# A change to a kernel

A Trainium2 kernel in Tile. Each change is traced through the code before it is run; then its result is given, and at the end why.

## The inputs

From the reference program:

~~~python
kernel_name = 'mk_decoder_postln_d1_seqx_r4_3c0ffb'
~~~

The reference program's inputs, by name, type and shape:

~~~text
x: float32 [16, 512, 256]
ctx_512: float32 [16, 64, 128]
L0_attn_pre_norm_w: float32 [256]
L0_attn_in_proj_w: float32 [768, 256]
L0_attn_short_w: float32 [768, 1, 3]
L0_attn_short_b: float32 [768]
L0_attn_log_poles: float32 [256, 16, 1]
L0_attn_residues: float32 [256, 16]
L0_attn_D_skip: float32 [256]
L0_attn_out_proj_w: float32 [256, 256]
L0_attn_post_norm_w: float32 [256]
L0_attn_l1_w: float32 [672, 256]
L0_attn_l2_w: float32 [672, 256]
L0_attn_l3_w: float32 [256, 672]
L0_xattn_Wk: float32 [256, 256]
L0_xattn_bk: float32 [256]
L0_xattn_Wq: float32 [256, 256]
L0_xattn_bq: float32 [256]
L0_xattn_Wv: float32 [256, 256]
L0_xattn_bv: float32 [256]
L0_xattn_Wck: float32 [128, 256]
L0_xattn_bck: float32 [256]
L0_xattn_Wcq: float32 [256, 256]
L0_xattn_bcq: float32 [256]
L0_xattn_Wcv: float32 [128, 256]
L0_xattn_bcv: float32 [256]
L0_xattn_Wp: float32 [256, 256]
L0_xattn_bp: float32 [256]
L0_ffn_U1: float32 [256, 64]
L0_ffn_V1: float32 [64, 1024]
L0_ffn_b1: float32 [1024]
L0_ffn_U2: float32 [1024, 64]
L0_ffn_V2: float32 [64, 256]
L0_ffn_b2: float32 [256]
~~~

## The kernel

This version passes the check below. Parts that the changes do not touch are left out, as marked.

~~~python
from contextlib import ExitStack
import concourse.bass as bass
import concourse.tile as tile
from concourse import mybir
from concourse._compat import with_exitstack
from concourse.masks import make_identity
F32 = mybir.dt.float32
I32 = mybir.dt.int32
AF = mybir.ActivationFunctionType
ALU = mybir.AluOpType
AX = mybir.AxisListType
PSUM = bass.MemoryType.PSUM
DRAM = bass.MemoryType.DRAM
P = 128
NEG = -1.0e30
HEADS = 16
HD = 16
SLOT = 32
VS = 17
VA = HEADS * VS + SLOT - VS + 1
HOLD = 1
FULL = (P, P)
SLOT_OF = (1, 0, 2, 3)
class Buf:
    def __init__(self, cls):
        self.cls, self.seen, self.left, self.slot, self.t = cls, [], 0, None, None
class View(Buf):
    def __init__(self, cls, shape):
        self.shape, self.tile_ = shape, None
        super().__init__(cls)
    @property
    def t(self):
        return self.shape(self.tile_)
    @t.setter
    def t(self, tile_):
        self.tile_ = tile_
class Op:
    def __init__(self, n, engines, cost, lat, prio, fn):
        self.n, self.engines, self.cost, self.lat, self.prio, self.fn = n, engines, cost, lat, prio, fn
        self.deps, self.users, self.bufs = set(), [], []
        self.ready, self.start, self.end, self.engine = 0.0, None, None, None
        self.tiling, self.urgent = FULL, False
# ... lines 43 to 50 stand in the diff
        o.tiling, o.urgent = tiling, urgent
        self.ops.append(o)
        o.deps.update(after)
        o.bufs.extend(holds)
        for items, writes in ((r, False), (w, True)):
            for item in items:
                b, part = item if isinstance(item, tuple) else (item, None)
                for p2, o2, w2 in b.seen:
                    if (writes or w2) and o2 is not o and (part is None or p2 is None or part == p2):
                        o.deps.add(o2)
                b.seen.append((part, o, writes))
# ... lines 62 to 68 stand in the diff
        if o.urgent or o.tiling == FULL:
            return 0
        return self.HOLD if tiling == FULL else -self.STAY / 2
    def schedule(self):
        import heapq
        for o in self.ops:
            for d in o.deps:
                d.users.append(o)
            for b in o.bufs:
                b.left += 1
        waits = {o: len(o.deps) for o in self.ops}
        free = {c: [(0.0, n) for n in range(len(ts))] for c, ts in self.tiles.items()}
        cand = {e: [] for e in self.ENGINES}
        until = dict.fromkeys(self.ENGINES, 0.0)
        events, left, done = [0.0], len(self.ops), []
        tiling = FULL
# ... lines 85 to 97 left out
        while left:
# ... lines 99 to 102 left out
            for e in self.ENGINES:
# ... lines 104 to 106 left out
                while cand[e]:
# ... lines 108 to 112 left out
                    if chosen is not None and o.prio - self.STAY >= rank:
                        break
                    if o.ready <= now and startable(o, now):
                        rank_ = o.prio + (self.change(o, tiling) if e == "PE" else 0)
                        if chosen is None or rank_ < rank:
                            chosen, rank = o, rank_
                        if e != "PE":
# ... lines 120 to 127 left out
                if e == "PE" and o.tiling != tiling:
                    o.empty = self.EMPTY[tiling[1]]
                    tiling = o.tiling
# ... lines 131 to 133 left out
                o.end = until[e] + o.lat
# ... lines 135 to 147 left out
                for u in o.users:
                    waits[u] -= 1
                    u.ready = max(u.ready, o.end if u.engines == [e] and not o.lat else o.end + self.CROSS)
# ... lines 151 to 153 left out
    def emit(self):
        for o in self.schedule():
            for b in o.bufs:
                b.t = self.tiles[b.cls][b.slot[1]]
            o.fn(o.engine)
@with_exitstack
def decoder_layer(
    ctx: ExitStack,
    tc: tile.TileContext,
    x: bass.AP,
    cross: bass.AP,
    pre_w: bass.AP,
    in_wT: bass.AP,
    conv_w: bass.AP,
    conv_b: bass.AP,
    poles: bass.AP,
    resid: bass.AP,
    skip: bass.AP,
    out_wT: bass.AP,
    post_w: bass.AP,
    l1T: bass.AP,
    l2T: bass.AP,
    l3T: bass.AP,
    wq: bass.AP,
    bq: bass.AP,
    wk: bass.AP,
    bk: bass.AP,
    wv: bass.AP,
    bv: bass.AP,
    wcq: bass.AP,
    bcq: bass.AP,
    wck: bass.AP,
    bck: bass.AP,
    wcv: bass.AP,
    bcv: bass.AP,
    wp: bass.AP,
    bp: bass.AP,
    u1: bass.AP,
    v1: bass.AP,
    b1: bass.AP,
    u2: bass.AP,
    v2: bass.AP,
    b2: bass.AP,
    out: bass.AP,
):
    nc = tc.nc
    B, T, D = x.shape
    TC, CC = cross.shape[1:]
    KD = D // P
    NT = T // P
    NZ = 3 * KD
    NS = poles.shape[2]
# ... lines 206 to 208 left out
    RANK, DFF = v1.shape
    NH = DFF // P
    G = HEADS * SLOT // P
    HPG = HEADS // G
    assert T == 512 and D == 256 and TC == 64 and CC == P and B <= 32 and FE == P // NT
    const = ctx.enter_context(tc.tile_pool(name="const", bufs=1))
    dram = ctx.enter_context(tc.tile_pool(name="dram", bufs=1, space=DRAM))
    ident = const.tile([P, P], F32, name="ident")
    make_identity(nc, ident)
    mask_qk = const.tile([P, P], F32, name="mask_qk")
    nc.gpsimd.memset(mask_qk, 0.0)
    nc.gpsimd.affine_select(
        out=mask_qk, in_=mask_qk, compare_op=ALU.is_ge, fill=NEG, base=0,
        pattern=[[-1, P]], channel_multiplier=1,
# ... lines 223 to 230 stand in the diff
        return [home.tile(shape, F32, name=f"{name}{k}") for k in range(n)]
    def pe(n):
        return 0.005 + 0.00167 * n
    def tiled(n):
        return 0.005 + 0.00167 * n
    def dve(n):
        return 0.16 + n / 960.0
    def act(n, bias=False):
        return 0.18 + n / 1200.0 + (0.12 if bias else 0.0)
    def pool_(n):
        return 0.2 + n / 470.0
    TR = 0.44
    ROWS4, ROWS2, COLS4, COLS2, BOTH = (SLOT, P), (P // 2, P), (P, SLOT), (P, P // 2), (P // 2, SLOT)
    def copy(e, dst, src):
        if e == "DVE":
            nc.vector.tensor_copy(dst, src)
        else:
            nc.scalar.copy(dst, src)
    def rsqrt_op(small, col, scl, eps, prio, cs=slice(0, NT)):
        def fn(e):
            st = small.t[:, cs, :]
            nc.gpsimd.tensor_scalar(st[:, :, 8:9], st[:, :, col : col + 1], scl, eps, ALU.mult, ALU.add)
            nc.gpsimd.tensor_tensor(st[:, :, 8:9], st[:, :, 8:9], mhalf[:, cs].unsqueeze(2), ALU.pow)
        plan.op("POOL", 1.4, fn, prio, r=[small], w=[(small, "r")])
    def rms_ops(x, prio):
        sq, junk = Buf("small"), Buf("junk")
        for c in range(NT):
            plan.op(
                "ACT", act(D) + 0.2,
                lambda e, c=c: nc.scalar.activation(
                    junk.t, x.t[:, c, :], AF.Square, accum_out=sq.t[:, c, 0:1]
                ),
                prio, r=[(x, c)], w=[(sq, c), junk],
# ... lines 264 to 277 stand in the diff
            ps = Buf("mm")
            def tr(e, k=k, ps=ps):
                for c in range(NT):
                    nc.tensor.transpose(ps.t[:, bass.ts(c, P)], view(src.t)[:, c, bass.ts(k, P)], ident)
            plan.op("PE", TR, tr, prio, r=[src], w=[ps])
            plan.op(
                "ACT DVE", (act(T), dve(T)), lambda e, k=k, ps=ps: copy(e, dst.t[:, k, :], ps.t), prio,
                r=[ps], w=[(dst, k)],
            )
        return dst
    R8 = 8
    NR = D // HPG
    with ExitStack() as front:
        fp_ = front.enter_context(tc.tile_pool(name="front", bufs=1))
# ... lines 292 to 304 stand in the diff
        inw = fp_.tile([P, KD, 3 * D], F32, name="inw")
        prew = fp_.tile([P, KD], F32, name="prew")
        cw = fp_.tile([P, NZ, 3], F32, name="cw")
        cb = fp_.tile([P, NZ], F32, name="cb")
        xv = fp_.tile([P, D, NT * B], F32, name="xv")
        lprow = dram.tile([D, NS], F32, name="lprow")
        near = fp_.tile([P, (D + 1) * NS], F32, name="near")
        nc.gpsimd.memset(near[:, D * NS :], 0.0)
# ... lines 313 to 334 stand in the diff
        XV, HPAD, NEAR, INW, CW, LP, W = (Buf("none") for _ in range(7))
        pool["none"] = [None] * 7
        marks = []
        def at_seq(b):
            return marks[b : b + 1] if b >= 0 else ()
        def load_in(dst, src, prio, w, after=()):
            plan.op("SP", 0.4, lambda e: nc.sync.dma_start(out=dst, in_=src), prio, w=w, lat=4.0, after=after)
        def project(b):
            pr = b * 100
            x_ = View("x", lambda t: t.rearrange("p (c d) -> p c d", c=NT))
            plan.op(
                "SP", 0.4,
                lambda e: nc.sync.dma_start(out=x_.t, in_=x[b].rearrange("(c p) d -> p c d", p=P)), pr - 1000,
                w=[x_], lat=4.0, after=at_seq(b - 3),
            )
            if b == 0:
                load_in(prew, pre_w, -900, [(INW, "p")])
                for k in range(KD):
                    load_in(inw[:, k, :], in_wT[bass.ts(k, P), :], -900, [(INW, k)])
                load_in(cw, conv_w, -890, [(CW, 0)])
                load_in(cb, conv_b, -890, [(CW, 1)])
                for k in range(KD):
                    plan.op(
                        "DVE", 0.9,
                        lambda e, k=k: nc.vector.tensor_scalar(
                            inw[:, k, :], inw[:, k, :], prew[:, k : k + 1], None, ALU.mult
                        ),
# ... lines 362 to 368 stand in the diff
            for m in (2, 4, 3, 5, 0, 1):
                ps, t = Buf("mm"), Buf("row")
                def mm(e, m=m, ps=ps):
                    for k in range(KD):
# ... lines 373 to 379 stand in the diff
                        t.t, ps.t, AF.Identity, bias=cb[:, m : m + 1], scale=cw[:, m, 2:3]
                    ),
                    pr + 10, r=[ps, CW], w=[t],
                )
                for lag in (1, 2):
                    plan.op(
                        "DVE", dve(T) + 0.05,
                        lambda e, m=m, lag=lag, ps=ps, t=t: nc.vector.scalar_tensor_tensor(
                            t.t[:, lag:], ps.t[:, 0 : T - lag], cw[:, m, 2 - lag : 3 - lag], t.t[:, lag:],
                            ALU.mult, ALU.add,
                        ),
                        pr + 10, r=[ps], w=[t],
                    )
                zs[m] = t
                if m < KD:
                    plan.op(
                        "SP", 0.4,
                        lambda e, m=m, t=t: nc.sync.dma_start(out=gates[b][:, bass.ts(m, T)], in_=t.t), pr,
                        r=[t], lat=3.0,
                    )
            for k in range(KD):
                plan.op(
                    "POOL", 1.3,
                    lambda e, a=zs[KD + k], c=zs[2 * KD + k]: nc.gpsimd.tensor_tensor(a.t, a.t, c.t, ALU.mult),
                    pr, r=[zs[2 * KD + k]], w=[zs[KD + k]],
                )
            for k in range(KD):
# ... lines 407 to 410 left out
                plan.op("PE", TR, tr, pr, r=[zs[KD + k]], w=[ps])
                plan.op(
                    "ACT DVE", (1.04, 1.04),
                    lambda e, k=k, ps=ps: copy(
                        e, xv[:, bass.ts(k, P), b :: B].rearrange("p d j -> p j d"),
                        ps.t.rearrange("p (j d) -> p j d", j=NT),
                    ),
                    pr, r=[ps], w=[(XV, (b, k))],
                )
        for b in range(B):
            project(b)
        for k, (dst, src) in enumerate(((lp, poles), (rs, resid))):
            load_in(dst[:, :, 0:NS], src, 100 + k, [(LP, k)], at_seq(0))
        load_in(sk, skip, 102, [(LP, 2)], at_seq(0))
        load_in(lprow.rearrange("(k p) n -> p k n", p=P), poles, 110, [(NEAR, "row")], at_seq(1))
        plan.op(
            "SP", 0.4,
            lambda e: nc.sync.dma_start(
                out=near[:, 0 : D * NS],
                in_=lprow.rearrange("d n -> (d n)").unsqueeze(0).to_broadcast([P, D * NS]),
            ),
            110, r=[(NEAR, "row")], w=[(NEAR, n) for n in range(8)], lat=9.0,
        )
        ps = Buf("mm")
        def turn_poles(e, ps=ps):
            for n, src in enumerate((lp, rs)):
                for c in range(HPG):
                    cols = ident.rearrange("p (q c r) -> p q c r", c=HPG, r=R8)[:, :, c, :]
                    for k in range(KD):
                        nc.tensor.matmul(
                            ps.t[bass.ts(c, SLOT), bass.ts(n * KD + k, NR // KD)], src[:, k, :], cols,
                            start=True, stop=True,
                        )
        plan.op("PE", 1.5, turn_poles, 170, r=[LP], w=[ps])
        for n, t in enumerate((lpT, rsT)):
            plan.op(
                "DVE", 0.25, lambda e, n=n, t=t, ps=ps: nc.vector.tensor_copy(t, ps.t[:, bass.ts(n, NR)]), 170,
                r=[ps], w=[(LP, f"T{n}")],
            )
        for k in range(KD):
            h = Buf("h")
            for n in range(NS):
                ee = Buf("e")
                plan.op(
                    "ACT", 0.36,
                    lambda e, k=k, n=n, ee=ee: nc.scalar.activation(
                        ee.t, steps, AF.Exp, scale=lp[:, k, n : n + 1]
                    ),
                    160, r=[(LP, 0)], w=[ee],
# ... lines 460 to 472 stand in the diff
                r=[h], w=[(HPAD, k)], lat=3.0,
            )
        plan.op(
            "SP", 0.4, lambda e: nc.sync.dma_start(out=hpad[D : D + 1, :], in_=zero_row), 160, w=[(HPAD, KD)],
            lat=3.0,
        )
        for n in range(8):
            plan.op(
                "ACT", 0.75,
                lambda e, n=n: nc.scalar.activation(
                    near[:, bass.ts(n, T)], near[:, bass.ts(n, T)], AF.Exp, scale=back
# ... lines 484 to 598 stand in the diff
        parts_ = [0]
        def fetch(dst, src):
            parts_[0] += 1
            n = parts_[0]
            load_in(dst, src, 450, [(W, n)], at_seq(min(2 + n // 4, B - 2)))
        def load(src, shape, name):
            t = weights.tile(shape, F32, name=name)
            fetch(t, src)
            return t
        def rows(src, name):
            return load(src.rearrange("(k p) f -> p k f", p=P), [P, src.shape[0] // P, src.shape[1]], name)
        def heads_in(src, kk, dst):
            flat = Buf("row")
            parts_[0] += 1
            n = parts_[0]
            plan.op(
                "SP", 0.4, lambda e: nc.sync.dma_start(out=flat.t, in_=src[bass.ts(kk, P), :]), 450, w=[flat],
                lat=4.0, after=at_seq(2 + n // 4),
            )
            plan.op(
                "POOL", 0.8,
                lambda e: nc.gpsimd.tensor_copy(
                    dst, flat.t.rearrange("p (h s) -> p h s", s=SLOT)[:, :, 1 : 1 + HD]
# ... lines 622 to 624 left out
        def slotted(parts, k, name):
            t = weights.tile([P, k, HEADS, SLOT], F32, name=name)
            if len(parts) == 1:
                nc.gpsimd.memset(t, 0.0)
            for src, at in parts:
                for kk in range(k):
                    heads_in(src, kk, t[:, kk, :, at : at + HD])
            return t.rearrange("p k h s -> p k (h s)")
        def slotted_bias(parts, name):
            t = weights.tile([P, G], F32, name=name)
            nc.gpsimd.memset(t, 0.0)
            for src, at in parts:
                for r in range(HPG):
                    rows_at = r * SLOT + at
                    fetch(t[rows_at : rows_at + HD, :], src[r * SLOT + 1 : r * SLOT + 1 + HD, :])
# ... lines 640 to 648 left out
        for n in range(2):
            for r in range(HPG):
                at = n * HPG * HD + r * HD
                fetch(bk_s[at : at + HD, :], bk[r * SLOT + 1 : r * SLOT + 1 + HD, n::2])
# ... lines 653 to 660 left out
        for k in range(KD):
            for wt in (w_l1, w_l2):
                plan.op(
                    "POOL", 2.0,
                    lambda e, k=k, wt=wt: nc.gpsimd.tensor_scalar(
                        wt[:, k, :], wt[:, k, :], postw[:, k : k + 1], None, ALU.mult
# ... lines 667 to 673 left out
        for n in range(2):
            half = bass.ts(n, RANK)
# ... lines 676 to 683 left out
        for par in range(2):
# ... lines 685 to 694 left out
        for n, src in enumerate((bv, bcv)):
# ... lines 696 to 702 left out
        bvb, ps = Buf("row"), Buf("mm")
        plan.op(
            "DVE", 0.4,
            lambda e: nc.vector.tensor_copy(
                bvb.t[:, 0 : KD * P].rearrange("p (k n) -> p k n", k=KD),
                bvt[:, 0, :].unsqueeze(2).to_broadcast([P, KD, P]),
# ... lines 709 to 716 left out
        plan.op("PE", 0.9, bias_mm, 900, r=[W, bvb], w=[ps])
        plan.op(
            "DVE", 0.4, lambda e: nc.vector.tensor_tensor(bias_p, ps.t[:, 0:D], bias_p, ALU.add), 900, r=[ps, W]
        )
        ctxT = weights.tile([CC, B * TC], F32, name="ctxT")
        cflat = cross.rearrange("b k c -> (b k) c")
        for n in range(B * TC // P):
            ct, ps_ = Buf("row"), Buf("mm")
            plan.op(
                "SP", 0.4, lambda e, n=n, ct=ct: nc.sync.dma_start(out=ct.t[:, 0:CC], in_=cflat[bass.ts(n, P), :]),
                900, w=[ct], lat=3.0, after=at_seq(4 + n),
            )
            plan.op(
                "PE", 0.15, lambda e, ct=ct, ps_=ps_: nc.tensor.transpose(ps_.t[:, 0:CC], ct.t[:, 0:CC], ident),
                900, r=[ct], w=[ps_],
            )
            plan.op(
                "ACT DVE", (0.3, 0.3), lambda e, n=n, ps_=ps_: copy(e, ctxT[:, bass.ts(n, P)], ps_.t[:, 0:CC]), 900,
# ... lines 735 to 739 left out
    psum = ctx.enter_context(tc.tile_pool(name="ps", bufs=1, space=PSUM, reuse_waits="tile"))
    scale = 1.0 / float(HD) ** 0.5
    pool = {
        "scores": tiles(psum, "scores", 1, [P, HPG, T]),
        "av": tiles(psum, "av", 1, [P, T]),
        "mm": tiles(psum, "mm", 3, [P, T]),
        "xt": tiles(kept, "xt", 5, [P, NT, D]),
        "yt": tiles(kept, "yt", 1, [P, KD, T]),
        "gate": tiles(kept, "gate", 1, [P, KD * T]),
        "y1": tiles(kept, "y1", 1, [P, NT, D]),
        "xT": tiles(kept, "xT", 3, [P, KD, T]),
        "gT": tiles(kept, "gT", 1, [P, NF, T]),
        "gE": tiles(kept, "gE", 1, [P, P]),
        "row": tiles(kept, "row", 6, [P, T]),
        "q": tiles(kept, "q", 11, [P, T]),
        "keys": tiles(kept, "keys", 5, [P, TC + T]),
        "kcs": tiles(kept, "kcs", 2, [P, 2, G, TC]),
        "ctx2": tiles(kept, "ctx2", 2, [CC, 2, TC]),
        "va": tiles(kept, "va", 2, [P, NT, VA]),
        "vc": tiles(kept, "vc", 2, [P, HEADS // 2, SLOT]),
        "maxes": tiles(kept, "maxes", 2, [P, NT, HPG, SLOT]),
        "ex": tiles(kept, "ex", 3, [P, HPG * T]),
        "nd": tiles(kept, "nd", 3, [P, 2, T]),
        "sums": tiles(kept, "sums", 2, [P // 2, P]),
        "dn": tiles(dram, "dn", 2, [2 * HPG, SLOT, 2, T]),
        "di": tiles(dram, "di", 2, [2 * HPG, 2, T]),
        "dk": tiles(dram, "dk", 2, [2 * HPG, SLOT, T]),
        "junk": tiles(kept, "junk", 1, [P, D]),
        "small": tiles(kept, "small", 8, [P, NT, 10]),
    }
    for t in pool["va"]:
        nc.gpsimd.memset(t, 0.0)
        nc.gpsimd.memset(t[:, :, 0 : HEADS * VS : VS], 1.0)
    for t in pool["vc"]:
        nc.gpsimd.memset(t, 0.0)
        nc.gpsimd.memset(t[:, :, 0:1], 1.0)
    for par in range(2):
        fixed = pool["row"][par]
        nc.gpsimd.memset(fixed, 0.0)
        nc.vector.tensor_scalar(fixed, fixed, first_rows[par], None, ALU.add)
        for t in pool["dk"]:
# ... lines 781 to 787 stand in the diff
    gelus_pe = [[] for _ in range(B + 3)]
    exps_pe = [[] for _ in range(B + 3)]
    def layernorm_ops(x, prio, at_once=NT):
        for c0 in range(0, NT, at_once):
            small, cs = Buf("small"), slice(c0, c0 + at_once)
            for c in range(c0, c0 + at_once):
                def stats(e, c=c, small=small):
                    nc.vector.bn_stats(small.t[:, c, 0:6], x.t[:, c, :])
                    nc.vector.bn_aggr(small.t[:, c, 6:8], small.t[:, c, 0:6])
                plan.op("DVE", 0.6, stats, prio, r=[(x, c)], w=[(small, c)])
            rsqrt_op(small, 7, 1.0, 1e-5, prio, cs)
            def shift(e, small=small, cs=cs):
                st = small.t[:, cs, :]
                nc.gpsimd.tensor_scalar(st[:, :, 9:10], st[:, :, 6:7], -1.0, None, ALU.mult)
                nc.gpsimd.tensor_tensor(st[:, :, 9:10], st[:, :, 9:10], st[:, :, 8:9], ALU.mult)
            plan.op("POOL", 0.5, shift, prio, w=[small])
            for c in range(c0, c0 + at_once):
                def norm(e, c=c, small=small):
                    st = small.t
                    nc.scalar.activation(
                        x.t[:, c, :], x.t[:, c, :], AF.Identity, bias=st[:, c, 9:10], scale=st[:, c, 8:9]
                    )
                plan.op("ACT", act(D, True) + 0.05, norm, prio, r=[small], w=[(x, c)])
    def to_tokens(xT, w, res, prio):
        for cp in range(NT // 2):
            ps = Buf("mm")
            for cc in range(2):
                for k in range(KD):
                    def mm(e, cp=cp, cc=cc, k=k, ps=ps):
                        nc.tensor.matmul(
                            ps.t[:, bass.ts(cc, D)], xT.t[:, k, bass.ts(2 * cp + cc, P)], w[:, k, :],
                            start=(k == 0), stop=(k == KD - 1),
                        )
                    plan.op("PE", pe(D), mm, prio, r=[xT], w=[ps])
            add_op(ps, res, res, cp, prio)
    def add_op(ps, src, dst, cp, prio):
        def fn(e):
            sl = slice(2 * cp, 2 * cp + 2)
            nc.vector.tensor_tensor(
                dst.t[:, sl, :], ps.t.rearrange("p (c d) -> p c d", c=2), src.t[:, sl, :], ALU.add
            )
        w = [(dst, 2 * cp), (dst, 2 * cp + 1)]
        plan.op("DVE", dve(T), fn, prio, r=[ps] + ([] if src is dst else [src]), w=w)
    def add_row(x, row, prio):
        def fn(e):
            nc.gpsimd.tensor_tensor(x.t, x.t, row.unsqueeze(1).to_broadcast([P, NT, D]), ALU.add)
        plan.op("POOL", pool_(NT * D), fn, prio, w=[x])
    def first_block(b, after):
# ... lines 836 to 851 stand in the diff
            plan.op(
                "POOL", pool_(T),
                lambda e, k=k: nc.gpsimd.tensor_tensor(
                    yt.t[:, k, :], yt.t[:, k, :], gate.t[:, bass.ts(k, T)], ALU.mult
                ),
                p0 - 100, r=[gate], w=[(yt, k)],
            )
        y1 = Buf("y1")
        for cp in range(NT // 2):
            ps = Buf("mm")
            for cc in range(2):
                for k in range(KD):
                    def outp(e, cp=cp, cc=cc, k=k, ps=ps):
                        nc.tensor.matmul(
                            ps.t[:, bass.ts(cc, D)], yt.t[:, k, bass.ts(2 * cp + cc, P)], outw[:, k, :],
                            start=(k == 0), stop=(k == KD - 1),
                        )
                    plan.op("PE", pe(D), outp, p0, r=[(yt, k)], w=[ps], after=after)
            add_op(ps, x_, y1, cp, p0)
        sq = rms_ops(y1, p0)
        for cp in range(NT // 2):
            sl = slice(2 * cp, 2 * cp + 2)
            plan.op(
                "POOL", pool_(T),
                lambda e, sl=sl: nc.gpsimd.tensor_tensor(x_.t[:, sl, :], x_.t[:, sl, :], y1.t[:, sl, :], ALU.add),
                p0, r=[(y1, 2 * cp), (y1, 2 * cp + 1)], w=[(x_, 2 * cp), (x_, 2 * cp + 1)],
            )
        scale_ops(y1, sq, p0, "ACT")
        zT = transposed(y1, lambda t: t, p0)
        gT = Buf("gT")
        for f in range(NF):
            halves = []
            for w in (w_l1, w_l2):
                ps = Buf("mm")
                for k in range(KD):
# ... lines 887 to 890 left out
                    gelus_pe[b].append(plan.op("PE", pe(T), mm, p1 - k, r=[(zT, k)], w=[ps]))
                    if f == HOLD:
# ... lines 893 to 895 left out
            ge = Buf("row")
# ... lines 897 to 901 left out
            plan.op(
                "DVE", dve(T),
                lambda e, f=f, pb=pb, ge=ge: nc.vector.tensor_tensor(
                    gT.t[:, f, :], pb.t, ge.t, ALU.mult
# ... lines 906 to 908 left out
        ps, ge, gE = Buf("mm"), Buf("row"), Buf("gE")
        def mm_e(e, ps=ps):
# ... lines 911 to 917 left out
        gelus_pe[b].append(plan.op("PE", 0.88, mm_e, p1, r=[zT], w=[ps], tiling=COLS4))
# ... lines 919 to 923 left out
        plan.op(
            "DVE", dve(P),
            lambda e, ps=ps, ge=ge: nc.vector.tensor_tensor(gE.t, ps.t[:, P : 2 * P], ge.t[:, 0:P], ALU.mult), p1,
            r=[ps, ge], w=[gE],
        )
        for cp in range(NT // 2):
# ... lines 930 to 943 left out
    def attention(b, x_):
        p0, p1, p3 = (b - 1) * 1000 + 600, b * 1000, (b + 1) * 1000 + 250
        xT = transposed(x_, lambda t: t, p0)
# ... lines 947 to 970 left out
        if b % 2 == 0:
# ... lines 972 to 980 left out
            plan.op(
# ... lines 982 to 986 left out
                p0, r=[ps], w=[kcs_of[-1]],
            )
        kcs = kcs_of[-1]
        twice, ps = Buf("ctx2"), Buf("mm")
# ... lines 991 to 1004 left out
        for half in range(2):
            part = bass.ts(half, TC)
            plan.op(
                "ACT DVE", (act(P), dve(P)),
                lambda e, half=half, part=part, ps=ps: copy(
# ... lines 1010 to 1069 left out
        def maxima(g):
            if g % 2 == 0:
                mxs[g] = mxs[g + 1] = Buf("maxes")
            q, kk, mx, par = qs[g], keys[g], mxs[g], g % 2
            ps_ = p1+10*g-50
            for use in (((1, TC), (0, TC)), ((2, TC), (3, None)), ((3, 0),)):
# ... lines 1076 to 1083 left out
                def mm(e, use=use, sc=sc):
                    at = 0
# ... lines 1086 to 1095 left out
                def mx_op(e, use=use, sc=sc):
# ... lines 1097 to 1103 left out
                    else:
                        at = (TC if i == 2 else 0) + i * P
# ... lines 1106 to 1121 left out
        def shifted(g):
# ... lines 1123 to 1127 left out
            for gg in range(g, g + 2):
                q = qs[gg]
                qas[gg], cqas[gg] = Buf("q"), Buf("q")
                for row, dst in ((self_rows[gg % 2], qas[gg]), (cross_rows[gg % 2], cqas[gg])):
                    plan.op(
                        "DVE", dve(T) + 0.05,
                        lambda e, row=row, dst=dst, q=q: nc.vector.scalar_tensor_tensor(
# ... lines 1135 to 1138 left out
        def sums(g0):
# ... lines 1140 to 1147 left out
            for uses in fills:
                sc, ex = Buf("scores"), Buf("ex")
                kqs = {g: (keys[g], qas[g]) for g, _ in uses}
                def mm(e, uses=uses, sc=sc):
                    at = 0
# ... lines 1153 to 1161 left out
                    "PE", sum(tiled(T - j * P) for _, j in uses), mm, p1 + 13,
# ... lines 1163 to 1171 left out
                at = 0
                for g, j in uses:
                    n = T - j * P
                    plan.op(
                        "POOL", 0.65,
                        lambda e, ex=ex, at=at: nc.gpsimd.affine_select(
                            out=ex.t.rearrange("p (r n) -> p r n", r=HPG)[:, :, at : at + P],
                            in_=ex.t.rearrange("p (r n) -> p r n", r=HPG)[:, :, at : at + P],
                            compare_op=ALU.is_ge, fill=0.0, base=0,
                            pattern=[[0, HPG], [1, P]], channel_multiplier=-1,
# ... lines 1182 to 1213 left out
                "PE", tiled(T) + 0.05, cm, p1 + 13, r=[kcs, cqas[g], cqas[g + 1]], w=[sc], tiling=(SLOT, P // 2),
# ... lines 1215 to 1223 left out
        def cross_sums(g):
            ex, pb_ = exc[g], p1 + 10 * g + 30
            cavs = [Buf("mm"), Buf("mm")]
            def cwm(e):
                for r in range(HPG):
                    for half in range(2):
                        part = bass.ts(half, TC)
# ... lines 1231 to 1234 left out
            plan.op("PE", tiled(T) + 0.05, cwm, pb_ - 6, r=[vc, ex], w=cavs, tiling=BOTH)
# ... lines 1236 to 1326 left out
    def ffn(b, x_):
        last = b == B - 1
        window, before = B + 1 if last else min(b + 3, B), len(x_.seen)
# ... lines 1330 to 1334 left out
        ps, pT = Buf("mm"), Buf("row")
# ... lines 1336 to 1341 left out
        for fp in range(NH // 2):
            hp = [Buf("mm"), Buf("mm")]
            def hm(e, fp=fp, hp=hp):
                for s in range(2):
                    half = bass.ts(s, RANK)
                    nc.tensor.matmul(hp[s].t, v1_s[half, bass.ts(fp, P)], pT.t[half, :], start=True, stop=True)
            gelus_pe[window].append(plan.op("PE", tiled(T), hm, p3, r=[pT], w=hp, tiling=ROWS2))
# ... lines 1349 to 1364 left out
            plan.op("PE", tiled(T), qm, p3 - 1, r=hT, w=[acc], tiling=COLS2)
        qT = Buf("row")
        plan.op("ACT DVE", (act(T), dve(T)), lambda e: copy(e, qT.t, acc.t), p3, r=[acc], w=[qT])
        for cp in range(NT // 2):
# ... lines 1369 to 1388 left out
    for b in range(B):
        x_ = first_block(b, begun)
# ... lines 1391 to 1416 left out
def kernel(**inputs):
# ... lines 1418 to 1421 left out
    at = {k[len("L0_attn_"):]: v for k, v in a.items() if k.startswith("L0_attn_")}
# ... lines 1423 to 1476 left out
~~~

## The check

Each version is built for the chip and then run in the instruction-level simulator with its race detector on. The run must end, and the outputs must be finite and agree with the reference within bounds. A version can fail by a data race, a semaphore race, a deadlock, NaN or inf, wrong values, a read of memory that it has not written, or a refusal by the build. The simulator fills memory that was never written with NaN and refuses most reads of bytes that still belong to an earlier tile. Tile gives a tile its slot at its first write; tiles of one tag take their slots in the order in which the code first writes them, while other ready work may be reordered; a deadlock over slots is found when the kernel is built. The race detector takes semaphore waits and drains, with what follows from them, as order. Queue order serves between TensorE's matmuls and transposes, except in the row-tile case below; on another engine it does not order a compute instruction's write after an earlier compute instruction's read, whatever the distance. It also counts as data races, when nothing orders them, two engines on one PSUM bank and 32-partition quadrant, reads included; two matmuls from different row tiles of one tiling mode into one bank and quadrant; and two Pool instructions in which different Q7 cores both read or both write the same 16 partitions, the cores being counted from each operand's start partition. A wait on an engine's compute instruction covers its earlier compute instructions. Most reads of SBUF or PSUM bytes last written under another tensor's name are refused, padding included.

## Change 1, to the kernel above

~~~diff
--- before.py
+++ after.py
@@ -43,8 +43,9 @@
 class Plan:
     ENGINES = ("PE", "DVE", "ACT", "POOL", "SP")
     CROSS = 0.18
-    def __init__(self, tiles):
+    def __init__(self, tiles, hold=0, stay=0):
         self.tiles, self.ops = tiles, []
+        self.HOLD, self.STAY = hold, stay
     EMPTY = {P: 0.215, P // 2: 0.16, P // 4: 0.145}
     def op(self, engines, cost, fn, prio, r=(), w=(), lat=0.0, after=(), tiling=FULL, urgent=False, holds=()):
         o = Op(len(self.ops), engines.split(), cost, lat, prio, fn)
@@ -62,7 +63,6 @@
                 if b not in o.bufs:
                     o.bufs.append(b)
         return o
-    HOLD, STAY = 1000, 1000
     def change(self, o, tiling):
         if o.tiling == tiling:
             return -self.STAY if tiling != FULL else 0
@@ -223,8 +223,9 @@
     )
     mhalf = const.tile([P, NT], F32, name="mhalf")
     nc.gpsimd.memset(mhalf, -0.5)
-    hpad = dram.tile([D + 1, P], F32, name="hpad")
-    yconv = dram.tile([NT, B, D, P], F32, name="yconv")
+    HB = P // 2
+    hpad = dram.tile([D + 1, HB], F32, name="hpad")
+    yconv = dram.tile([2, NT, B, D, HB], F32, name="yconv")
     gates = dram.tile([B, P, KD * T], F32, name="gates")
     weights = ctx.enter_context(tc.tile_pool(name="weights", bufs=1))
     def tiles(home, name, n, shape):
@@ -264,14 +265,14 @@
             )
         rsqrt_op(sq, 0, 1.0 / D, 1e-6, prio)
         return sq
-    def scale_ops(x, sq, prio, on="DVE"):
+    def scale_ops(x, sq, prio, on):
         for c in range(NT):
             def fn(e, c=c):
-                if e == "DVE":
-                    nc.vector.tensor_scalar(x.t[:, c, :], x.t[:, c, :], sq.t[:, c, 8:9], None, ALU.mult)
+                if e == "POOL":
+                    nc.gpsimd.tensor_scalar(x.t[:, c, :], x.t[:, c, :], sq.t[:, c, 8:9], None, ALU.mult)
                 else:
                     nc.scalar.activation(x.t[:, c, :], x.t[:, c, :], AF.Copy, scale=sq.t[:, c, 8:9])
-            plan.op(on, 0.4 if on == "DVE" else act(D, True), fn, prio, r=[sq], w=[(x, c)])
+            plan.op(on, pool_(D) if on == "POOL" else act(D, True), fn, prio, r=[sq], w=[(x, c)])
     def transposed(src, view, prio, dst=None):
         dst = dst or Buf("xT")
         for k in range(KD):
@@ -292,13 +293,14 @@
         fps = front.enter_context(tc.tile_pool(name="psf", bufs=1, space=PSUM))
         pool = {
             "mm": tiles(fps, "fmm", 8, [P, T]),
-            "x": tiles(fp_, "fx", 11, [P, R8 * P]),
-            "row": tiles(fp_, "frow", 9, [P, T]),
-            "state": tiles(fp_, "state", 2, [P, R8, HPG * B]),
+            "x": tiles(fp_, "fx", 10, [P, R8 * P]),
+            "row": tiles(fp_, "frow", 8, [P, T]),
+            "state": tiles(fp_, "state", 2, [P, R8, 2 * NT * B]),
+            "far": tiles(fp_, "far", 2, [P, R8, HB]),
             "small": tiles(fp_, "fsmall", 4, [P, NT, 10]),
             "junk": tiles(fp_, "fjunk", 1, [P, D]),
-            "h": tiles(fp_, "h", 1, [P, P]),
-            "e": tiles(fp_, "e", 2, [P, P]),
+            "h": tiles(fp_, "h", 1, [P, HB]),
+            "e": tiles(fp_, "e", 2, [P, HB]),
             "tmp": tiles(fp_, "tmp", 1, [P, R8, B]),
         }
         plan = Plan(pool)
@@ -313,22 +315,33 @@
         lp = fp_.tile([P, KD, SLOT], F32, name="lp")
         rs = fp_.tile([P, KD, SLOT], F32, name="rs")
         sk = fp_.tile([P, KD], F32, name="sk")
-        zero_row = fp_.tile([1, P], F32, name="zero_row")
+        zero_row = fp_.tile([1, HB], F32, name="zero_row")
         nc.gpsimd.memset(zero_row, 0.0)
         nc.gpsimd.memset(lp, 0.0)
         nc.gpsimd.memset(rs, 0.0)
         lpT = fp_.tile([P, NR], F32, name="lpT")
         rsT = fp_.tile([P, NR], F32, name="rsT")
         aT = fp_.tile([P, NR], F32, name="aT")
-        ramp_i = fp_.tile([P, P], I32, name="ramp_i")
-        steps = fp_.tile([P, P], F32, name="steps")
-        ramp = fp_.tile([P, P], F32, name="ramp")
+        ramp_i = fp_.tile([P, HB], I32, name="ramp_i")
+        steps = fp_.tile([P, HB], F32, name="steps")
+        ramp = fp_.tile([P, HB], F32, name="ramp")
+        tri = fp_.tile([P, HB], F32, name="tri")
+        nc.gpsimd.memset(tri, 1.0)
+        for n in range(2):
+            half = bass.ts(n, HB)
+            nc.gpsimd.affine_select(
+                out=tri[half, :], in_=tri[half, :], compare_op=ALU.is_ge, fill=0.0, base=HB - 1,
+                pattern=[[-1, HB]], channel_multiplier=-1,
+            )
         back = fp_.tile([P, 1], F32, name="back")
-        nc.gpsimd.iota(ramp_i, pattern=[[-1, P]], base=P - 1, channel_multiplier=0)
+        nc.gpsimd.iota(ramp_i, pattern=[[-1, HB]], base=HB - 1, channel_multiplier=0)
         nc.vector.tensor_copy(steps, ramp_i)
         nc.vector.tensor_scalar(ramp, steps, 1.0, None, ALU.add)
         back_i = fp_.tile([P, 1], I32, name="back_i")
-        nc.gpsimd.iota(back_i, pattern=[[0, 1]], base=P - 1, channel_multiplier=-1)
+        for n in range(2):
+            nc.gpsimd.iota(
+                back_i[bass.ts(n, HB), :], pattern=[[0, 1]], base=HB - 1, channel_multiplier=-1
+            )
         nc.vector.tensor_copy(back, back_i)
         for t in pool["state"]:
             nc.gpsimd.memset(t[:, :, 0:B], 0.0)
@@ -362,7 +375,7 @@
                         -900, r=[(INW, "p")], w=[(INW, k)],
                     )
             sq = rms_ops(x_, pr - 120)
-            scale_ops(x_, sq, pr - 120)
+            scale_ops(x_, sq, pr - 120, "POOL")
             xT = transposed(x_, lambda t: t, pr - 120, View("x", lambda t: t.rearrange("p (k n) -> p k n", k=KD)))
             marks.append(plan.ops[-1])
             zs = {}
@@ -373,7 +386,7 @@
                         nc.tensor.matmul(
                             ps.t, inw[:, k, bass.ts(m, P)], xT.t[:, k, :], start=(k == 0), stop=(k == KD - 1)
                         )
-                plan.op("PE", KD * pe(T), mm, pr + 10, r=[xT, INW], w=[ps])
+                plan.op("PE", KD * pe(T), mm, pr + 10, r=[xT, INW], w=[ps], holds=[t])
                 plan.op(
                     "ACT", act(T, True),
                     lambda e, m=m, ps=ps, t=t: nc.scalar.activation(
@@ -460,13 +473,13 @@
                 )
                 def add(e, k=k, n=n, ee=ee, h=h):
                     if n == 0:
-                        nc.vector.tensor_scalar(h.t[:, 0:P], ee.t, rs[:, k, n : n + 1], None, ALU.mult)
+                        nc.vector.tensor_scalar(h.t, ee.t, rs[:, k, n : n + 1], None, ALU.mult)
                     else:
                         nc.vector.scalar_tensor_tensor(
-                            h.t[:, 0:P], ee.t, rs[:, k, n : n + 1], h.t[:, 0:P], ALU.mult, ALU.add
+                            h.t, ee.t, rs[:, k, n : n + 1], h.t, ALU.mult, ALU.add
                         )
                     if n == NS - 1:
-                        nc.vector.tensor_tensor(h.t[:, P - 1 : P], h.t[:, P - 1 : P], sk[:, k : k + 1], ALU.add)
+                        nc.vector.tensor_tensor(h.t[:, HB - 1 : HB], h.t[:, HB - 1 : HB], sk[:, k : k + 1], ALU.add)
                 plan.op("DVE", 0.32, add, 160, r=[ee, (LP, 1), (LP, 2)], w=[h])
             plan.op(
                 "SP", 0.4, lambda e, k=k, h=h: nc.sync.dma_start(out=hpad[bass.ts(k, P), :], in_=h.t), 160,
@@ -484,115 +497,119 @@
                 ),
                 170, w=[(NEAR, n)],
             )
-        plan.op("ACT", 0.4, lambda e: nc.scalar.activation(aT, lpT, AF.Exp, scale=float(P)), 170, r=[(LP, "T0")], w=[(NEAR, "a")])
+        plan.op("ACT", 0.4, lambda e: nc.scalar.activation(aT, lpT, AF.Exp, scale=float(HB)), 170, r=[(LP, "T0")], w=[(NEAR, "a")])
         for blk in range(NR // R8):
             pc = 5000 + blk * 100
             d0 = blk * R8 * HPG
             toes = []
-            for c in range(HPG):
-                toe = View("x", lambda t: t.rearrange("p (d u) -> p d u", u=P))
-                def load_toe(e, toe=toe, at=d0 + c * R8):
-                    hp = hpad[at : at + R8, :]
-                    src = bass.AP(hp.tensor, hp.offset, [[1, P], [1, R8 * P]])
-                    nc.sync.dma_start(out=toe.t.rearrange("p d u -> p (d u)"), in_=src)
-                early = blk * HPG + c < 5
+            for cp in range(HPG // 2):
+                toe = View("x", lambda t: t.rearrange("p (d u) -> p d u", u=HB))
+                def load_toe(e, toe=toe, at=d0 + cp * 2 * R8):
+                    hp = hpad[at : at + 2 * R8, :]
+                    for n in range(2):
+                        src = bass.AP(hp.tensor, hp.offset, [[1, HB], [1, 2 * R8 * HB]])
+                        nc.sync.dma_start(out=toe.t[bass.ts(n, HB)].rearrange("p d u -> p (d u)"), in_=src)
+                early = blk * HPG // 2 + cp < 5
                 plan.op(
-                    "SP", 0.4, load_toe, pc - 50, r=[HPAD], w=[toe], lat=4.0,
-                    after=at_seq(4 + c if early else B - 1),
+                    "SP", 1.0, load_toe, pc - 50, r=[HPAD], w=[toe], lat=4.0,
+                    after=at_seq(4 + 2 * (blk * HPG // 2 + cp) if early else B - 1),
                 )
                 plan.op(
-                    "POOL", 1.35,
-                    lambda e, toe=toe: nc.gpsimd.affine_select(
-                        out=toe.t, in_=toe.t, compare_op=ALU.is_ge, fill=0.0, base=P - 1,
-                        pattern=[[0, R8], [-1, P]], channel_multiplier=-1,
+                    "POOL", pool_(2 * R8 * HB),
+                    lambda e, toe=toe: nc.gpsimd.tensor_tensor(
+                        toe.t, toe.t, tri.unsqueeze(1).to_broadcast([P, 2 * R8, HB]), ALU.mult
                     ),
                     pc - 50, w=[toe],
                 )
                 toes.append(toe)
-            ps, st = Buf("mm"), Buf("state")
-            far = View("x", lambda t: t.rearrange("p (r u) -> p r u", u=P))
+            pss, st = [Buf("mm"), Buf("mm")], Buf("state")
+            far = Buf("far")
             for rr in range(0, R8, 2):
-                def near_mm(e, rr=rr, ps=ps, d0=d0):
+                def near_mm(e, rr=rr, pss=pss, d0=d0):
                     for r in range(rr, rr + 2):
                         for c in range(HPG):
                             d = d0 + c * R8 + r
-                            nc.tensor.matmul(
-                                ps.t[bass.ts(c, SLOT), bass.ts(r, (NT - 1) * B)],
-                                near[:, d * NS : d * NS + SLOT], xv[:, d, 0 : (NT - 1) * B],
-                                start=True, stop=True,
-                            )
-                plan.op("PE", 0.25, near_mm, pc, r=[XV, NEAR], w=[ps], tiling=COLS4)
-            def evac_state(e, ps=ps, st=st, blk=blk):
-                n = (NT - 1) * B
-                nc.vector.tensor_tensor(
-                    st.t[:, :, B:], ps.t[:, 0 : R8 * n].rearrange("p (r n) -> p r n", n=n),
-                    rsT[:, bass.ts(blk, R8)].unsqueeze(2).to_broadcast([P, R8, n]), ALU.mult,
-                )
-            plan.op("DVE", 0.6, evac_state, pc, r=[ps, (LP, "T1")], w=[st])
-            for j in range(2, NT):
+                            for n in range(2):
+                                half = bass.ts(n, HB)
+                                nc.tensor.matmul(
+                                    pss[n].t[bass.ts(c, SLOT), bass.ts(r, NT * B)],
+                                    near[half, d * NS : d * NS + SLOT], xv[half, d, :], start=True, stop=True,
+                                )
+                plan.op("PE", 0.45, near_mm, pc, r=[XV, NEAR], w=pss, tiling=BOTH, holds=[st])
+            for n in range(2):
+                def evac_state(e, n=n, ps=pss[n], st=st, blk=blk):
+                    cols = (NT - n) * B
+                    at = NT * B if n == 0 else B
+                    nc.vector.tensor_tensor(
+                        st.t[:, :, at : at + cols], ps.t.rearrange("p (r n) -> p r n", r=R8)[:, :, 0:cols],
+                        rsT[:, bass.ts(blk, R8)].unsqueeze(2).to_broadcast([P, R8, cols]), ALU.mult,
+                    )
+                plan.op("DVE", 0.7, evac_state, pc, r=[pss[n], (LP, "T1")], w=[(st, n)])
+            for j in range(2, 2 * NT):
+                before, at = ((j - 1) % 2 * NT + (j - 1) // 2) * B, (j % 2 * NT + j // 2) * B
+                def step(e, before=before, at=at, st=st, blk=blk, tmp=None):
+                    eng = nc.vector if e == "DVE" else nc.gpsimd
+                    eng.tensor_tensor(
+                        tmp.t, st.t[:, :, before : before + B],
+                        aT[:, bass.ts(blk, R8)].unsqueeze(2).to_broadcast([P, R8, B]), ALU.mult,
+                    )
+                    eng.tensor_tensor(st.t[:, :, at : at + B], st.t[:, :, at : at + B], tmp.t, ALU.add)
                 tmp = Buf("tmp")
                 plan.op(
-                    "POOL", 0.5,
-                    lambda e, j=j, tmp=tmp, st=st, blk=blk: nc.gpsimd.tensor_tensor(
-                        tmp.t, st.t[:, :, bass.ts(j - 1, B)],
-                        aT[:, bass.ts(blk, R8)].unsqueeze(2).to_broadcast([P, R8, B]), ALU.mult,
-                    ),
-                    pc, r=[st, (NEAR, "a")], w=[tmp],
-                )
-                plan.op(
-                    "POOL", 0.5,
-                    lambda e, j=j, tmp=tmp, st=st: nc.gpsimd.tensor_tensor(
-                        st.t[:, :, bass.ts(j, B)], st.t[:, :, bass.ts(j, B)], tmp.t, ALU.add
-                    ),
-                    pc, r=[tmp], w=[st],
+                    "DVE POOL", (0.6, 1.0), lambda e, step=step, tmp=tmp: step(e, tmp=tmp), pc,
+                    r=[(NEAR, "a")], w=[st, tmp],
                 )
             for r in range(R8):
                 plan.op(
-                    "ACT", 0.36,
+                    "ACT", 0.3,
                     lambda e, r=r, far=far, blk=blk: nc.scalar.activation(
                         far.t[:, r, :], ramp, AF.Exp, scale=lpT[:, blk * R8 + r : blk * R8 + r + 1]
                     ),
                     pc, r=[(LP, "T0")], w=[(far, r)],
                 )
             ys = [Buf("mm") for _ in range(HPG)]
+            for cp in range(HPG // 2):
+                def toe_mm(e, cp=cp, ys=ys, toe=toes[cp], d0=d0):
+                    for r in range(R8):
+                        for cc in range(2):
+                            c = 2 * cp + cc
+                            for n in range(2):
+                                half = bass.ts(n, HB)
+                                nc.tensor.matmul(
+                                    ys[c].t[bass.ts(n ^ cc, HB), bass.ts(r, HB)], xv[half, d0 + c * R8 + r, :],
+                                    toe.t[half, cc * R8 + r, :], start=(r == 0), stop=False,
+                                    skip_group_check=True,
+                                )
+                plan.op("PE", 1.2, toe_mm, pc + 10, r=[XV, toes[cp]], w=ys[2 * cp : 2 * cp + 2], tiling=(HB, HB))
+            for rr in range(0, R8, R8 // 2):
+                def far_mm(e, rr=rr, ys=ys, st=st, far=far):
+                    for r in range(rr, rr + R8 // 2):
+                        for n in range(2):
+                            for c in range(HPG):
+                                part = slice(c * SLOT, c * SLOT + NS)
+                                nc.tensor.matmul(
+                                    ys[c].t[bass.ts(n ^ c % 2, HB), bass.ts(r, HB)],
+                                    st.t[part, r, bass.ts(n, NT * B)], far.t[part, r, :],
+                                    start=False, stop=True, skip_group_check=True,
+                                )
+                plan.op("PE", 0.95, far_mm, pc + 10, r=[st, far], w=ys, tiling=(SLOT, P // 2))
             for c in range(HPG):
-                def toe_mm(e, c=c, ys=ys, toe=toes[c], d0=d0):
-                    for rp in range(R8 // 2):
-                        for par in range(2):
-                            r = par * R8 // 2 + rp
-                            nc.tensor.matmul(
-                                ys[c].t[bass.ts(par, 64), bass.ts(rp, P)], xv[:, d0 + c * R8 + r, :],
-                                toe.t[:, r, :], start=(rp == 0), stop=False, skip_group_check=True,
-                            )
-                plan.op("PE", 0.9, toe_mm, pc + 10, r=[XV, toes[c]], w=[ys[c]], tiling=COLS2)
-            for par in range(2):
-                def far_mm(e, par=par, ys=ys, st=st, far=far):
-                    for rp in range(R8 // 2):
-                        r = par * R8 // 2 + rp
-                        for c in range(HPG):
-                            part = slice(c * SLOT, c * SLOT + NS)
-                            nc.tensor.matmul(
-                                ys[c].t[bass.ts(par, 64), bass.ts(rp, P)], st.t[part, r, :], far.t[part, r, :],
-                                start=False, stop=True, skip_group_check=True,
-                            )
-                plan.op("PE", 0.65, far_mm, pc + 10, r=[st, far], w=ys, tiling=(SLOT, P // 2))
-            for c in range(HPG):
-                o = View("row", lambda t: t.rearrange("p (q u) -> p q u", u=P))
+                o = View("row", lambda t: t.rearrange("p (q u) -> p q u", u=HB))
                 plan.op(
                     "ACT DVE", (act(T), dve(T)),
                     lambda e, c=c, o=o, ys=ys: copy(
-                        e, o.t, ys[c].t.rearrange("p (q u) -> p q u", u=P)[:, :, ::-1]
+                        e, o.t, ys[c].t.rearrange("p (q u) -> p q u", u=HB)[:, :, ::-1]
                     ),
                     pc + 10, r=[ys[c]], w=[o],
                 )
-                for par in range(2):
+                for n in range(2):
                     plan.op(
                         "ACT", 0.1,
-                        lambda e, c=c, o=o, par=par, d0=d0: nc.scalar.dma_start(
-                            out=yconv.rearrange("j b d t -> (j b) d t")[
-                                :, d0 + c * R8 + par * R8 // 2 : d0 + c * R8 + (par + 1) * R8 // 2, :
+                        lambda e, c=c, o=o, n=n, d0=d0: nc.scalar.dma_start(
+                            out=yconv[n].rearrange("j b d t -> (j b) d t")[
+                                :, d0 + c * R8 : d0 + (c + 1) * R8, :
                             ],
-                            in_=o.t[bass.ts(par, 64)],
+                            in_=o.t[bass.ts(n ^ c % 2, HB)],
                         ),
                         pc + 10, r=[o], lat=3.0,
                     )
@@ -781,7 +798,7 @@
             nc.sync.dma_start(out=t[bass.ts(par, HPG), HD:, :], in_=fixed[0 : HPG * HD, :])
     for t in pool["maxes"]:
         nc.gpsimd.memset(t, 0.0)
-    plan = Plan(pool)
+    plan = Plan(pool, 1000, 1000)
     mlp_pe = [[] for _ in range(B + 3)]
     gelus = [[] for _ in range(B + 3)]
     exps = [[] for _ in range(B + 3)]
@@ -836,16 +853,17 @@
         p0, p1, p2 = (b - 2) * 1000 + 300, (b - 1) * 1000 + 100, (b - 1) * 1000 + 150
         yt, gate, x_ = Buf("yt"), Buf("gate"), Buf("xt")
         def load_y(e, k):
-            nc.sync.dma_start(
-                out=yt.t[:, k, :].rearrange("p (j t) -> p j t", j=NT),
-                in_=yconv[:, b, bass.ts(k, P), :].rearrange("j p t -> p j t"),
-            )
+            for n in range(2):
+                nc.sync.dma_start(
+                    out=yt.t[:, k, :].rearrange("p (j n t) -> p j n t", n=2, t=HB)[:, :, n],
+                    in_=yconv[n, :, b, bass.ts(k, P), :].rearrange("j p t -> p j t"),
+                )
         def load_g(e):
             nc.sync.dma_start(out=gate.t, in_=gates[b])
         def load_x(e):
             nc.sync.dma_start(out=x_.t, in_=x[b].rearrange("(c p) d -> p c d", p=P))
         for k in range(KD):
-            plan.op("SP", 0.1, lambda e, k=k: load_y(e, k), p0 - 500, w=[(yt, k)], lat=4.0)
+            plan.op("SP", 1.0, lambda e, k=k: load_y(e, k), p0 - 500, w=[(yt, k)], lat=4.0)
         plan.op("SP", 0.1, load_g, p0 - 500, w=[gate], lat=4.0)
         plan.op("SP", 0.1, load_x, p0 - 500, w=[x_], lat=4.0)
         for k in range(KD):
~~~

### Trace

1. The hunks in order.
- `Plan.__init__`: `HOLD`, `STAY` per plan; front plan 0, second plan 1000.
- `hpad` becomes [257, 64]; `yconv` becomes [2, NT, B, D, 64].
- `scale_ops`: DVE branch replaced by `nc.gpsimd.tensor_scalar`.
- Front pools: `fx` 11→10, `frow` 9→8, `state` width 2·NT·B, new `far`, `h` and `e` 64 wide.
- Constants 64 wide; new `tri`; `back_i` in two iota halves.
- `project`: scale on POOL; `holds=[t]`.
- Filter `h`: 64 taps, skip at column 63.
- Block loop: `aT` scale 64; `toe` in two halves, multiplied by `tri`; two `pss` banks; recurrence over 8 chunks; `toe_mm`, `far_mm` into `ys[0..3]`; stores to `yconv[n]`.
- `load_y` in two DMAs.

2. The value of B. The old `toe_mm` writes 64 output partitions from `xv[:, d, :]`, whose columns are NT·B, so NT·B = 64 and B = 16. `near` has D·NS = 8·T = 4096 loaded columns, so NS = 16. NR = 64, 8 blocks. The old state width HPG·B is 64; the new one is 128.

3. SBUF space per partition. `fx` −4096; `frow` −2048; `state` 2×(4096−2048) = +4096; `far` 2×2048 = +4096; `h` −256; `e` −512; `ramp_i`, `steps`, `ramp` −768; `zero_row` −256; `tri` +256. Net +512 bytes. The passing total cannot be formed, since lines 640 to 702 allocate weights unseen; growth is small.

4. PSUM. `fmm` has 8 banks; a block holds 2 `pss` and 4 `ys`, 6 in all. `pss` are released by `evac_state`, which needs only `st`, held from `near_mm` on. `near_mm` writes columns r·64, r = 0..7, ending at 512: one bank exactly.

5. Pool operands. Does an instruction read and write the same 16 partitions from different cores? `tri[half]` is both `in_` and `out`, one start partition. The toe multiply, `step` and the Pool scale start all operands at partition 0, all in SBUF. Across instructions, `tri` is written by `memset` from partition 0, then by `affine_select` from partition 64, where the core count restarts; Tile puts the write-after-write wait on the shared tile, and the later read by the multiply gets a read-after-write wait. The two selects, and the two iotas, touch disjoint partitions 0–63 and 64–127. With the channel counted from the operand's start, `back` is 63−p in each half and `tri[p,u]` is 1 where p+u ≤ 63. The code relies on that counting by issuing per half with equal `base`; the Trainium skill does not say it for iota.

6. `load_toe`. Source `[[1, HB], [1, 2*R8*HB]]` from `hpad` row `at`: the largest element is at·64 + 63 + 1023. Last trip: blk 7, d0 = 224, cp 1, at = 240: 15360 + 1086 = 16446. `hpad` has 257·64 = 16448 elements, so in bounds; row 256 is written from `zero_row`. The destination is 1024 columns, the `fx` width. A mask by multiplication would pass NaN on; every element read is a written row of `hpad` (finite exps times `rs`), and `r=[HPAD]` makes the load follow all three parts. The masked entries become zero.

7. Toeplitz values. `steps[u]` = 63−u, so `hpad[d,v]` is the tap at lag 63−v, skip at lag 0. `toe[p,i,u]` = `hpad[at+i, p+u]` for p+u ≤ 63, lag 63−u−p. Output column u is time 63−u in the chunk, restored by `[:, :, ::-1]`. Channel: `toe.t[half, cc*R8 + r]` is at + cc·8 + r = d0 + (2cp+cc)·8 + r, equal to the `xv` index.

8. State layout. `xv[p, d, j·16+b]` is token j·128+p, so half n of j is chunk q = 2j+n. The incoming state of chunk q sits at `(q%2*NT + q//2)*B`. `evac_state` n = 0: 64 columns at 64; chunk 2j feeds q = 2j+1 at (4+j)·16. n = 1: 48 columns at 16; chunk 2j+1 feeds q = 2j+2 at (j+1)·16, j = 0..2. Columns 0:16 are set by `memset(t[:, :, 0:B], 0.0)` and never rewritten. Recurrence: j = 2, before 64, at 16; j = 3, before 16, at 80; j = 5, before 32, at 96; j = 7, before 48, at 112, ending at 128. Each step adds exp(64·lp) times the preceding state, which is already complete. `w=[st, tmp]` with part None chains all steps after both evacuations.

9. `far_mm` values. `ramp` = 64−u = t+1 for t = 63−u; `near` weighs token p by exp(lp·(63−p)); the total lag is 64−p+t, the true distance. `st.t[part, r, ts(n, 64)]` gives chunks 2j+n with columns (j b), matching `xv[half n]`. `n ^ c % 2` parses as n ^ (c % 2), equal to `n ^ cc`; the store uses the same expression.

10. Written-bits in `ys`. For fixed c the output half is n^cc, so each bank and half gets one `start=True`, at r = 0. The Trainium skill, "PSUM — Partial Sum Buffer", states that this clears the bits of the whole bank on the written quadrants only, and that later matmuls without it overwrite where the bit is clear. So r = 1..7 overwrite their columns, the other half is independent, and `far_mm` adds once per (n, r). `w=ys` orders it after both `toe_mm`.

11. Row-tile conflicts. Do two row tiles of one mode share a bank and quadrant?
- `near_mm`, tiling (64, 32): row half n writes `pss[n]`, separate banks.
- `toe_mm`, tiling (64, 64): bank `ys[c]`, row half 0 writes output half cc, row half 1 writes 1^cc; different quadrants. Each bank and half sees a single row tile for all r.
- `far_mm`, tiling (32, 64): row tile c writes only bank `ys[c]`.
- `toe_mm` and `far_mm` share bank and quadrant from different rows but in different modes, outside the stated rule.
- Bank reuse: a new `near_mm` on a former `pss` bank with the other half follows the DVE evacuation, which waited on the earlier matmuls. A new `toe_mm` on a former `ys` bank follows the single whole-bank copy likewise. With hold and stay at 0, modes may alternate more, yet every PSUM buffer has a reader on ACT or DVE before release.

12. Planner slots. `holds=[t]` takes a `frow` slot with the bank, so 8 banks cannot fill while rows are missing; a sequence holds at most 6 rows of 8. Early `toe` loads number 5 (`blk*HPG//2 + cp < 5`, marks 4 to 12 of 16), leaving 5 `fx` slots for `x_` and `xT`, 2 per sequence; loads are limited by `at_seq(b - 3)`. Three prefetched `x_` plus one `xT` fit. `startable` is left out.

13. `load_y`. `p (j n t)` places token j·128 + n·64 + t from `yconv[n, j, b]`; both n, all 64 (j b) rows and all 256 channels are stored. The stores are in the earlier plan, ordered by Tile on the DRAM tile.

14. Weighing. No step finds a certain fault. What remains possible: a space refusal on 512 bytes, a different channel counting in the half-tile iota and select, a planner stall. The riskiest new access is `toe_mm`, two row tiles into one bank; `ys[c].t[bass.ts(n ^ cc, HB), ...]` keeps them on different quadrants. The forecast is a pass.

Verdict before the run: it passes the check (chance of passing: 77 in 100).

### Result

The version passed the check. It also gave the right result on a Trainium2 chip.

## Why change 1 passed

A near version failed with a data race:

~~~text
PsumBankConflict: PSUM bank conflict (core 0): PE WRITE(fmm3_87) and the earlier PE WRITE(fmm3_87) both use PSUM bank 3, partitions 0-31, and nothing orders them: the earlier instruction is PE instruction #553 and engine PE is only synchronized with PE instructions through #468. PSUM collision: two Tensor Engine matmuls from different row tiles (stationary operands at SBUF partitions 64 and 0, tiling mode 64x64) write the same PSUM bank quadrant (partitions 0-63 and 0-63) without ordering. The PE array runs different row tiles of one tiling mode concurrently; on trn2 this is NRT error 1004 (PSUM_COLLISION) at 4 or more fp32 columns per matmul and silently wrong sums at 1-2 columns.
[cut]
~~~

From that version to this one (the hunks that bear on the fault; one other is left out):

~~~diff
--- before.py
+++ after.py
@@ -569,27 +569,25 @@
                 )
             ys = [Buf("mm") for _ in range(HPG)]
-            for c in range(HPG):
-                def toe_mm(e, c=c, ys=ys, toes=toes, d0=d0):
-                    for rp in range(R8 // 2):
+            for cp in range(HPG // 2):
+                def toe_mm(e, cp=cp, ys=ys, toe=toes[cp], d0=d0):
+                    for r in range(R8):
+                        for cc in range(2):
+                            c = 2 * cp + cc
+                            for n in range(2):
+                                half = bass.ts(n, HB)
+                                nc.tensor.matmul(
+                                    ys[c].t[bass.ts(n ^ cc, HB), bass.ts(r, HB)], xv[half, d0 + c * R8 + r, :],
+                                    toe.t[half, cc * R8 + r, :], start=(r == 0), stop=False,
+                                    skip_group_check=True,
+                                )
+                plan.op("PE", 1.2, toe_mm, pc + 10, r=[XV, toes[cp]], w=ys[2 * cp : 2 * cp + 2], tiling=(HB, HB))
+            for rr in range(0, R8, R8 // 2):
+                def far_mm(e, rr=rr, ys=ys, st=st, far=far):
+                    for r in range(rr, rr + R8 // 2):
                         for n in range(2):
-                            cc = (c + 2 * n) % HPG
-                            half = bass.ts(n, HB)
-                            for par in range(2):
-                                r = par * R8 // 2 + rp
-                                nc.tensor.matmul(
-                                    ys[cc].t[bass.ts(par, 64), n * 256 + rp * HB : n * 256 + (rp + 1) * HB],
-                                    xv[half, d0 + cc * R8 + r, :], toes[cc // 2].t[half, cc % 2 * R8 + r, :],
-                                    start=(rp == 0 and c < 2), stop=False, skip_group_check=True,
-                                )
-                plan.op("PE", 0.6, toe_mm, pc + 10, r=[XV] + toes, w=ys, tiling=(HB, HB))
-            for n in range(2):
-                def far_mm(e, n=n, ys=ys, st=st, far=far):
-                    for rp in range(R8 // 2):
-                        for par in range(2):
-                            r = par * R8 // 2 + rp
                             for c in range(HPG):
                                 part = slice(c * SLOT, c * SLOT + NS)
                                 nc.tensor.matmul(
-                                    ys[c].t[bass.ts(par, 64), n * 256 + rp * HB : n * 256 + (rp + 1) * HB],
+                                    ys[c].t[bass.ts(n ^ c % 2, HB), bass.ts(r, HB)],
                                     st.t[part, r, bass.ts(n, NT * B)], far.t[part, r, :],
                                     start=False, stop=True, skip_group_check=True,
~~~

The exposed place is `toe_mm`: it now runs in tiling `(HB, HB)`, with the stationary operand `xv[half, ...]` starting at partition 0 or 64, and both row tiles write the same bank `ys[c]`. The deciding rule is in the message: two matmuls from different row tiles of one tiling mode may not write one bank quadrant unordered. The Trainium skill, "PSUM — Partial Sum Buffer", states the same.

The line that keeps it right is `ys[c].t[bass.ts(n ^ cc, HB), bass.ts(r, HB)]`. For a fixed bank, each row half owns one 64-partition output half for all eight r.

The near version wrote `ys[cc].t[bass.ts(par, 64), n * 256 + ...]` with `cc = (c + 2 * n) % HPG`. Both halves then reached the same partitions of a bank, apart only in columns. At c = 0, n = 1, row tile 64 writes `ys[2]`, partitions 0-63; at c = 2, n = 0, row tile 0 writes them again. That is likely the pair in `fmm3_87`, matching "partitions 64 and 0, tiling mode 64x64". The shared `w=ys` orders only the issue on TensorE.

The earlier passing `toe_mm` read all 128 partitions of `xv`, a single row tile.

The trace in hindsight. Step 11 decided it: "row half 0 writes output half cc, row half 1 writes 1^cc; different quadrants", the line that the near version lacks. Step 3 could not form the SBUF total, step 12 rested on the left-out `startable`, and step 5 left the channel counting of the half-tile iota and select open. The build and the correct values, on the chip too, settle all three for these shapes. Step 11 closed the `toe_mm` and `far_mm` pair on their differing tiling modes; the race detector accepted that, and the chip run gave the right result.

To carry over. When a change splits a matmul's contraction into row tiles of one tiling mode, list for each PSUM bank and quadrant which row tiles write it, across all ops that share the bank. Disjoint columns and TensorE queue order do not separate them; different quadrants or banks do.
